# A change to a kernel

A Trainium2 kernel in raw Bass for eight cores. Each change is traced through the code before it is run; then its result is given, and at the end why.

## The inputs

From the reference program:

~~~python
kernel_name = 'mk_hybrid_d1_jaxref_1024_564f90'
~~~

The reference program's inputs, by name, type and shape, before any split over the cores:

~~~text
L0_attn_a_x: float32 [8, 4096, 1024]
L0_attn_a_Wq: float32 [2048, 1024]
L0_attn_a_Wkv_down: float32 [64, 1024]
L0_attn_a_Wk_up: float32 [2048, 64]
L0_attn_a_Wv_up: float32 [2048, 64]
L0_attn_a_Wo: float32 [1024, 2048]
L0_attn_b_q_w: float32 [1024, 1024]
L0_attn_b_q_b: float32 [1024]
L0_attn_b_k_w: float32 [1024, 1024]
L0_attn_b_k_b: float32 [1024]
L0_attn_b_v_w: float32 [1024, 1024]
L0_attn_b_v_b: float32 [1024]
L0_attn_b_out_w: float32 [1024, 1024]
L0_attn_b_out_b: float32 [1024]
L0_attn_b_proj: float32 [256, 64]
L0_attn_b_gamma: float32 [1024]
L0_attn_b_beta: float32 [1024]
L0_ffn_router_indices: int32 [2048, 2]
L0_ffn_routing_weights: float32 [2048, 8]
L0_ffn_gate_up_proj: float32 [8, 1024, 2048]
L0_ffn_gate_up_proj_bias: float32 [8, 2048]
L0_ffn_down_proj: float32 [8, 1024, 1024]
L0_ffn_down_proj_bias: float32 [8, 1024]
~~~

## The kernel

This version passes the check below. Parts that the changes do not touch are left out, as marked.

~~~python
import numpy as np
from contextlib import ExitStack
import concourse.bass as bass
import concourse.mybir as mybir
from concourse.bass_utils import run_bass_kernel_spmd
F32 = mybir.dt.float32
F16 = mybir.dt.float16
I32 = mybir.dt.int32
AX = mybir.AxisListType.X
AF = mybir.ActivationFunctionType
OP = mybir.AluOpType
NCORES = 8
T = 4096
D = 1024
NT = T // 128
A_HEADS = 8
B_HEADS = 16
LN2_EPS = 1e-6
LN_EPS = 1e-5
RSQRT_SEED = 0x5F3759DF
# ... lines 21 to 26 stand in the diff
    ntok, topk = ri.shape
    groups, rows, picks = [], [], []
    for e in range(N_EXP):
        toks = [t for t in range(ntok) if any(int(ri[t, j]) == e for j in range(topk))]
# ... lines 31 to 46 stand in the diff
    GT, groups = rt["GT"], rt["groups"]
    din = lambda n, sh, dt=F32: nc.dram_tensor(n, sh, dt, kind="ExternalInput").ap()
    x_in = din("x", [T, D])
    Wq = din("Wq", [2048, D])
    Wkv = din("Wkv", [64, D])
    Wku = din("Wku", [2048, 64])
    Wvu = din("Wvu", [2048, 64])
    Wo = din("Wo", [D, 2048])
    qw = din("qw", [D, D]); kw = din("kw", [D, D]); vw = din("vw", [D, D]); ow = din("ow", [D, D])
    qbcol = din("qbcol", [128, 8]); kbcol = din("kbcol", [128, 8]); vbcol = din("vbcol", [128, 8])
    ob_rep = din("ob_rep", [128, D])
    gam_rep = din("gam_rep", [128, D]); bet_rep = din("bet_rep", [128, D])
    proj4 = din("proj4", [128, 256])
    W1p = din("W1p", [N_EXP, D, 2048])
    W2 = din("W2", [N_EXP, D, D])
    b1cols = din("b1cols", [128, 16 * N_EXP])
# ... lines 63 to 69 stand in the diff
    xres = dsc("xres", [T, D])
    xnd = dsc("xnd", [2048, D], F16)
    W1c = dsc("W1c", [N_EXP * 1024, 2048], F16)
    W2c = dsc("W2c", [N_EXP * 1024, 1024], F16)
    Bc = dsc("Bc", [4 * 1024, 1024], F16)
    es = ExitStack()
    with es:
        A1 = es.enter_context(nc.sbuf_tensor("A1", [128, 32768], F16))
        A2 = es.enter_context(nc.sbuf_tensor("A2", [128, 24576], F16))
        A3 = es.enter_context(nc.sbuf_tensor("A3", [128, 40960], F16))
        id_sb = es.enter_context(nc.sbuf_tensor("id_sb", [128, 128], F16))
        tri_sb = es.enter_context(nc.sbuf_tensor("tri_sb", [128, 128], F16))
        A4 = es.enter_context(nc.sbuf_tensor("A4", [128, 6656], F16))
        projT2 = es.enter_context(nc.sbuf_tensor("projT2", [128, 256], F16))
        neghalf = es.enter_context(nc.sbuf_tensor("neghalf", [128, 256], F16))
        ones = es.enter_context(nc.sbuf_tensor("ones", [128, 64], F16))
# ... lines 86 to 93 stand in the diff
        rs_a = es.enter_context(nc.sbuf_tensor("rs_a", [128, 2 * 4 * 3], F32))
        scp = [es.enter_context(nc.psum_tensor(f"sc{i}", [128, 1024], F32)) for i in range(2)]
        pv = [es.enter_context(nc.psum_tensor(f"pv{i}", [128, 512], F32)) for i in range(4)]
        pb = [scp[0].ap()[:, 0:512], scp[0].ap()[:, 512:1024], scp[1].ap()[:, 0:512], scp[1].ap()[:, 512:1024],
              pv[0].ap(), pv[1].ap()]
        pt = [pv[2].ap().bitcast(F16), pv[3].ap().bitcast(F16)]
        def v1(ar, c0, cols):
            return ar.ap()[:, c0:c0 + cols]
        def vf(ar, c0, cols_f32):
            return ar.ap().bitcast(F32)[:, c0 // 2:c0 // 2 + cols_f32]
        XT = [[v1(A1, g * 4096 + kc * 512, 512) for kc in range(8)] for g in range(8)]
# ... lines 105 to 129 left out
        aTB = [v1(A1, 16512 + i * 4096, 4096) for i in range(2)]
        stf = [vf(A1, 24704 + j * 520, 260) for j in range(8)]
        st16b = [v1(A1, 28864 + j * 260, 260) for j in range(8)]
        st16r = [v1(A1, 30944 + i * 260, 260) for i in range(2)]
        att = [v1(A1, 31984, 512), v1(A4, 2048, 512)]
        MVB = vf(A1, 32496, 64)
# ... lines 136 to 142 stand in the diff
        vwB = [v1(A2, c * 1024, 1024) for c in range(8)]
        owB = [v1(A2, 8192 + c * 1024, 1024) for c in range(8)]
        gmrf = vf(A2, 16384, 1024)
        btrf = vf(A2, 18432, 1024)
        obrf = vf(A2, 20480, 1024)
        atmB = v1(A2, 22528, 1024)
        atoB = v1(A2, 23552, 512)
        qpT = [v1(A3, i * 2048, 2048) for i in range(2)]
        kpT = [v1(A3, 4096 + i * 2048, 2048) for i in range(2)]
        kpN = [v1(A3, 8192 + i * 2048, 2048) for i in range(2)]
        linB = [[v1(A3, 12288 + (i * 4 + w) * 512, 512) for w in range(2)] for i in range(2)]
        sqB = [[v1(A3, 12288 + (i * 4 + 2 + w) * 512, 512) for w in range(2)] for i in range(2)]
        qwB = [v1(A3, 16384 + c * 1024, 1024) for c in range(8)]
# ... lines 156 to 172 stand in the diff
        sS = [vf(A1, 28800 + i * 1024, 512) for i in range(2)]
        sems = {}
        def S(name):
            if name not in sems:
# ... lines 177 to 187 stand in the diff
        NPAIR = A_HEADS // 2
        NIT = NPAIR * 8
        NPRE = NG + 8 + 2 * NPAIR
        def rows_before(g):
            return 1 + 4 * (g + 1) + max(g - 2, 0)
# ... lines 193 to 223 left out
        NSLOT = 64
        NCH = NSLOT + 8
# ... lines 226 to 233 left out
        for _s in range(NCH):
# ... lines 235 to 249 left out
            if _s + 1 < NSLOT:
                BF += [("f", 6 * (_s + 1) + _i) for _i in range(6)]
        BG_AT = {u: n for n, u in enumerate(BG)}
        BF_AT = {u: n for n, u in enumerate(BF)}
        def norms_of(s):
# ... lines 255 to 261 stand in the diff
            v.tensor_scalar(tt.bitcast(I32), vv.bitcast(I32), 1, None, OP.arith_shift_right).then_inc(S(sem), 1)
            v.wait_ge(S(sem), m + 1)
            v.tensor_scalar(yy.bitcast(I32), tt.bitcast(I32), -1, RSQRT_SEED, OP.mult, OP.add
                            ).then_inc(S(sem), 1)
            v.wait_ge(S(sem), m + 2)
            for r in range(3):
                v.tensor_tensor(tt, yy, yy, OP.mult).then_inc(S(sem), 1)
                v.wait_ge(S(sem), m + 3 * r + 3)
                v.scalar_tensor_tensor(tt, tt, -0.5, vv, OP.mult, OP.mult).then_inc(S(sem), 1)
                v.wait_ge(S(sem), m + 3 * r + 4)
                if r < 2:
                    v.scalar_tensor_tensor(yy, tt, 1.5, yy, OP.add, OP.mult).then_inc(S(sem), 1)
                    v.wait_ge(S(sem), m + 3 * r + 5)
# ... lines 275 to 288 left out
        def gp_rows_ready(g, p):
# ... lines 290 to 293 left out
            if p == 1:
                g.wait_ge(S("b_v"), 2 * NT)
        def gp_rows_in(g, p, u0, u1):
            for u in range(u0, min(u1, GT)):
                if u >= NX:
                    g.wait_ge(S("f_tr"), p * GT + u - NX + 1)
                g.indirect_dma_start(xgS[u % NX], None, xnd, bass.IndirectOffsetOnAxis(idxT.ap()[:, u:u + 1], 0)
                                     ).then_inc(S(f"d_gx{u % NX}"), 16)
        def gp_sums_in(g, p, gi):
            acc = xres if p == 0 else out
# ... lines 304 to 321 stand in the diff
            acc = xres if p == 0 else out
            e, tile0, tiles, n = groups[gi]
# ... lines 324 to 339 stand in the diff
            for dst, w in ((kust, Wku), (vust, Wvu)):
                g.dma_start(out=dst.rearrange("p (c w) -> p c w", c=16),
                            in_=w.rearrange("(c p) w -> c p w", p=128).transpose([1, 0, 2])
                            ).then_inc(S("d_kv"), 16)
            for c in range(16):
                g.dma_start(out=wq_stage[c], in_=Wq[c * 128:(c + 1) * 128, :]).then_inc(S("d_wq"), 16)
            g.wait_ge(S("xb"), NT)
# ... lines 347 to 349 left out
            def root(vv, c0, c1, n):
                yy, tt = yyP[:, c0:c1], ttP[:, c0:c1]
# ... lines 352 to 354 left out
                for r in range(3):
                    g.tensor_tensor(tt, yy, yy, OP.mult).then_inc(S("p_nr"), 1)
                    g.wait_ge(S("p_nr"), 12 * n + 4 * r + 2)
                    g.tensor_tensor(tt, tt, vv, OP.mult).then_inc(S("p_nr"), 1)
                    g.wait_ge(S("p_nr"), 12 * n + 4 * r + 3)
                    g.tensor_scalar(tt, tt, -0.5, 1.5, OP.mult, OP.add).then_inc(S("p_nr"), 1)
                    g.wait_ge(S("p_nr"), 12 * n + 4 * r + 4)
                    if r < 2:
                        g.tensor_tensor(yy, yy, tt, OP.mult).then_inc(S("p_nr"), 1)
                        g.wait_ge(S("p_nr"), 12 * n + 4 * r + 5)
            def rows_root(i):
                g.wait_ge(S("r_ag"), i + 1)
                g.tensor_scalar(vvP[:, 0:1], mvR[:, 1:2], LN_EPS, None, OP.add).then_inc(S("p_vv"), 1)
# ... lines 368 to 373 left out
            for e in range(N_EXP):
                if e >= 2:
                    g.wait_ge(S(f"d_cast{e % 2}"), 96 * (e // 2))
                for dst, src, parts in ((W1c, W1p, 4), (W2c, W2, 2)):
                    rows = D // parts
                    for q in range(parts):
# ... lines 380 to 385 left out
                        g.dma_start(out=dst[e * D + q * rows:e * D + (q + 1) * rows, :],
                                    in_=src[e, q * rows:(q + 1) * rows, :]).then_inc(S(f"d_cast{e % 2}"), 16)
# ... lines 388 to 396 left out
            def prep(i):
                x, r = xoB[i % 3], RB[i % 2]
                g.wait_ge(S(f"d_bo{i % 3}"), 16 * (i // 3 + 1))
                g.wait_ge(S("b_rs"), i + 1)
                if i >= 2:
                    g.wait_ge(S("b_fin"), i - 1)
                g.tensor_scalar(r, x, MVB[:, 2 * i:2 * i + 1], RSB[:, i:i + 1], OP.subtract, OP.mult
                                ).then_inc(S("b_pa"), 1)
                g.wait_ge(S("b_pa"), i + 1)
# ... lines 406 to 416 stand in the diff
                    xin, xout = norms_of(s)
                    lanes = [i for i in range(2) if (xin, xout)[i] is not None]
                    if not lanes:
                        continue
                    c0, c1 = lanes[0], lanes[-1] + 1
                    for i in lanes:
                        if i == 0:
                            g.wait_ge(S("b_agi"), xin + 1)
                            g.tensor_scalar(vvP[:, 0:1], MVB[:, 2 * xin + 1:2 * xin + 2], LN_EPS, None, OP.add
                                            ).then_inc(S("p_vv"), 1)
                        else:
                            g.wait_ge(S("b_ago"), xout + 1)
                            g.tensor_scalar(vvP[:, 1:2], mvO[:, 1:2], LN2_EPS, None, OP.add).then_inc(S("p_vv"), 1)
# ... lines 430 to 433 left out
                    if xin is not None:
                        g.tensor_tensor(RSB[:, xin:xin + 1], yyP[:, 0:1], ttP[:, 0:1], OP.mult).then_inc(S("b_rs"), 1)
                    if xout is not None:
                        if xout > 0:
                            g.wait_ge(S("b_fin"), xout)
                        g.tensor_tensor(rsO, yyP[:, 1:2], ttP[:, 1:2], OP.mult).then_inc(S("b_ro"), 1)
                elif s >= 10 and (s - 10) // 2 < 16:
                    k = (s - 10) // 2
                    g.wait_ge(S("r_ag"), 16 + k + 1)
                    if n > 0 and norms_of(s - 1)[0] is not None:
                        g.wait_ge(S("b_rs"), norms_of(s - 1)[0] + 1)
                    g.tensor_scalar(vvP[:, 0:1], mvR[:, 1:2], LN_EPS, None, OP.add).then_inc(S("p_vv"), 1)
# ... lines 446 to 449 left out
                    g.wait_ge(S("r_xn"), 16 + k)
                    g.tensor_tensor(rsR, yyP[:, 0:1], ttP[:, 0:1], OP.mult).then_inc(S("r_rs"), 1)
            gp_ffn(g, 1)
        def sp_w1(s, p, g, q):
            sl, e = (g + 1) % 2, groups[g][0]
# ... lines 455 to 461 stand in the diff
        def sp_w2(s, p, g):
            e = groups[g][0]
# ... lines 464 to 483 stand in the diff
            s.wait_ge(S("f_tr"), GT)
# ... lines 485 to 499 stand in the diff
                    for q in range(4):
                        sp_w1(s, p, g + 2, q)
                    sp_w2(s, p, g + 2)
# ... lines 503 to 521 stand in the diff
                if i >= 8:
                    s.wait_ge(S("xb"), i - 7)
                s.dma_start(out=xt_n[i % 8], in_=x_in[i * 128:(i + 1) * 128, :]).then_inc(S(f"d_xg{i // 4 % 2}"), 16)
            s.wait_ge(S("pre_pe"), NPRE)
            for i in range(NT + 3):
                if i < NT:
                    if i >= 4:
                        s.wait_ge(S(f"d_st{i % 4}"), 16 * (i // 4))
# ... lines 530 to 540 left out
                if i >= 3:
                    k = i - 3
                    s.wait_ge(S("fil_ev"), FG_AT[("o", k, 1)] + 1)
                    s.dma_start(out=xres[k * 128:(k + 1) * 128, :], in_=xr_n[k % 4]).then_inc(S(f"d_st{k % 4}"), 16)
                    if k < 16:
                        s.wait_ge(S("r_xn"), k + 1)
                        s.dma_start(out=xnd[k * 128:(k + 1) * 128, :], in_=xnB[k % 2]).then_inc(S(f"d_xn{k % 2}"), 16)
            for g in range(min(2, NGRP)):
                sp_b2(s, 0, g)
            for q in range(4):
                s.wait_ge(S(f"d_st{q}"), 16 * 8)
            if NGRP > 1:
                for q in range(2):
                    sp_w1(s, 0, 1, q)
                sp_w2(s, 0, 1)
            sp_ffn(s, 0)
            def xo_in(i):
                if i >= 3:
# ... lines 559 to 571 stand in the diff
                    if i < NT:
                        sp_xi(s, i)
                    if k >= 0:
                        s.wait_ge(S("b_fin"), k + 1)
                        s.dma_start(out=out[k * 128:(k + 1) * 128, :], in_=xoB[k % 3]).then_inc(S(f"d_bst{k % 3}"), 16)
                elif sl >= 11:
                    k = (sl - 11) // 2
                    if k < 16:
                        s.wait_ge(S("r_xn"), 16 + k + 1)
                        s.dma_start(out=xnd[k * 128:(k + 1) * 128, :], in_=xnB[1]).then_inc(S(f"d_xn{k % 2}"), 16)
                    if k + 3 < NT:
                        xo_in(k + 3)
                if sl == NSLOT - 1:
                    s.wait_ge(S("b_qk"), 2 * NSLOT)
                    for q in range(4):
                        sp_w1(s, 1, 0, q)
# ... lines 588 to 604 stand in the diff
                s.wait_ge(S(f"d_bst{q}"), 16 * n_of(q, 3, NT))
            sp_ffn(s, 1)
        def b_bank(t, use):
            n = BG_AT[use]
# ... lines 609 to 642 left out
        def pe_b_v(t, n):
            i, half = n // 2, n % 2
# ... lines 645 to 647 left out
            for kc in range(8):
                mm = t.matmul(bank, xt[:, kc * 512 + (i % 4) * 128:kc * 512 + (i % 4) * 128 + 128],
                              vwB[kc][:, half * 512:(half + 1) * 512], start=(kc == 0), stop=(kc == 7))
            mm.then_inc(S("b_v"), 1)
        def pe_b_qk(t, s, w):
# ... lines 653 to 655 left out
            for kc in range(8):
                mm = t.matmul(bank, (qwB, kwB)[w][kc][:, j * 128:(j + 1) * 128],
                              XTB[b % 2][:, kc * 512:(kc + 1) * 512], start=(kc == 0), stop=(kc == 7))
            mm.then_inc(S("b_qk"), 1)
        def pe_b_feat(t, s, f):
# ... lines 661 to 665 left out
            if f < 4:
# ... lines 667 to 670 left out
                for h in range(2):
                    mm = t.matmul(pair[:, h * 512:(h + 1) * 512], neghalf.ap()[h * 64:(h + 1) * 64, 0:128],
                                  sq[h * 64:(h + 1) * 64, :], start=False, stop=True)
            else:
                for tt in range(2):
                    c0 = ((f - 4) * 2 + tt) * 128
# ... lines 677 to 680 left out
                    for h in range(2):
                        o = h * 512 + tt * 256
                        mm = t.matmul(pair[:, o:o + 256], sq[h * 64:(h + 1) * 64, c0:c0 + 128],
                                      neghalf.ap()[h * 64:(h + 1) * 64, :], start=False, stop=True)
            mm.then_inc(S("b_ft"), 1)
        def pe_b_at(t, s):
            t.wait_ge(S("b_exp"), 6 * s + 4)
            pair = b_pair(t, ("at", s))
            for c in range(4):
                for h in range(2):
                    for mc in range(2):
                        o = mc * 1024 + h * 512 + c * 128
                        mm = t.matmul(pair[:, (c * 2 + h) * 128:(c * 2 + h + 1) * 128], kpT[s % 2][:, o:o + 128],
                                      qpT[s % 2][:, o:o + 128], start=(mc == 0), stop=(mc == 1))
            mm.then_inc(S("b_at"), 1)
        def pe_b_ato(t, s):
            t.wait_ge(S("b_exp"), 6 * s + 4)
            bank = b_bank(t, ("t", s))
            for p in range(2):
                for h in range(2):
                    for mc in range(2):
                        o = mc * 1024 + h * 512 + p * 256
                        mm = t.matmul(bank[:, (p * 2 + h) * 128:(p * 2 + h + 1) * 128], kpT[s % 2][:, o:o + 128],
                                      qpT[s % 2][:, o + 128:o + 256], start=(mc == 0), stop=(mc == 1))
            mm.then_inc(S("b_tt"), 1)
        def pe_b_step(t, s, p):
# ... lines 707 to 709 left out
            if p == 0 or b < 7:
# ... lines 711 to 713 left out
                for h in range(2):
                    for mc in range(2):
                        for c in (2 * p, 2 * p + 1):
                            v0 = c * 1040 + (2 * j + h) * 65
                            o = h * 1024 + c * 256 + mc * 128
                            mm = t.matmul(pv[3].ap()[:, (h * 2 + mc) * 65:(h * 2 + mc + 1) * 65],
# ... lines 720 to 734 left out
            for c in (2 * p, 2 * p + 1):
                for h in range(2):
# ... lines 737 to 745 left out
                    for i, (lhs, rhs) in enumerate(parts):
                        mm = t.matmul(pv[2].ap()[:, o:o + 65], lhs, rhs, start=(i == 0), stop=(i == len(parts) - 1))
# ... lines 748 to 754 left out
        def pe_b_out(t, n):
            i, half = n // 2, n % 2
# ... lines 757 to 759 left out
            for j in range(8):
                o = j * 512 + (i % 4) * 128
                mm = t.matmul(bank, aTB[b % 2][:, o:o + 128], owB[j][:, half * 512:(half + 1) * 512],
                              start=(j == 0), stop=(j == 7))
            mm.then_inc(S("b_o"), 1)
        def pe_ffn_rows_in(t, p, g):
            for u in range(groups[g][1], groups[g][1] + groups[g][2]):
                t.wait_ge(S(f"d_gx{u % NX}"), 16 * (p * n_of(u % NX, NX, GT) + u // NX + 1))
                if p * GT + u >= 2:
                    t.wait_ge(S("f_tev"), p * GT + u - 1)
# ... lines 770 to 774 left out
        def pe_ffn(t, p):
            for g, (e, tile0, tiles, n) in enumerate(groups):
                sl = (g + 1) % 2
                t.wait_ge(S(f"d_w1{sl}"), 64 * (p * n_of((sl + 1) % 2, 2, NGRP) + g // 2 + 1))
                t.wait_ge(S("f_tev"), p * GT + tile0 + tiles)
                for j in range(8):
                    q = p * NJ + 8 * g + j
                    if p == 1 and g == 0 and NSLOT - 7 + j < 2 * NT:
                        pe_b_out(t, NSLOT - 7 + j)
                    for half in range(2):
# ... lines 785 to 792 stand in the diff
                    pe_ffn_rows_in(t, p, g + 1)
                t.wait_ge(S(f"d_w2{g % 2}"), 16 * (p * n_of(g % 2, 2, NGRP) + g // 2 + 1))
                t.wait_ge(S("f_i"), p * NJ + 8 * (g + 1))
                if p == 1 and g == 0:
                    t.wait_ge(S("b_res"), 2 * NT)
                for tt in range(tiles):
                    m = min(128, n - tt * 128)
                    for half in range(2):
                        x = p * ND + 2 * (tile0 + tt) + half
                        if x >= 2:
# ... lines 803 to 809 stand in the diff
            t.wait_ge(S("d_bv"), 32)
            for i in range(4):
                pe_b_x(t, i)
                pe_b_v(t, 2 * i)
# ... lines 814 to 821 left out
            for half in range(2):
                bank = b_bank(t, ("b", half))
                for kc in range(8):
                    mm = t.matmul(bank, vbx[:, kc * 128:(kc + 1) * 128], owB[kc][:, half * 512:(half + 1) * 512],
                                  start=(kc == 0), stop=(kc == 7))
                mm.then_inc(S("b_ob"), 1)
# ... lines 828 to 867 left out
        def pe_program(t):
# ... lines 869 to 887 left out
            def latent(g, n):
                t.wait_ge(S("ptn_ev"), rows_before(g))
                bank = pre_fill(t, n)
                for kc in range(8):
                    mm = t.matmul(bank, wkv2[:, kc * 128:(kc + 1) * 128], XT[g][kc],
# ... lines 893 to 902 left out
            for g in range(NG + 2):
# ... lines 904 to 911 left out
                if g == 4:
                    t.wait_ge(S("d_wq"), 256)
                    for kc in range(8):
                        bank = pre_fill(t, n)
                        for h in range(A_HEADS):
                            for m in range(2):
                                mm = t.matmul(bank[:, h * 64:(h + 1) * 64],
# ... lines 919 to 924 left out
                    for qb in range(2):
                        for j in range(NPAIR):
                            bank = pre_fill(t, n)
                            for kc in range(8):
                                mm = t.matmul(bank, GTh[kc][:, j * 128:(j + 1) * 128], XT[qb][kc],
# ... lines 930 to 935 left out
            def scores(x):
# ... lines 937 to 942 left out
                for hh in range(2):
                    r0 = hh * 64
                    mm = t.matmul(scp[x % 2].ap()[:, hh * 512:(hh + 1) * 512],
# ... lines 946 to 948 left out
            def piece(group, i):
# ... lines 950 to 954 left out
                if kind == "q":
                    mm = t.matmul(bank, GTh[i][:, b * 128:(b + 1) * 128], XT[a][i], start=(i == 0), stop=(i == 7))
                elif kind == "w":
                    t.wait_ge(S("d_wo"), 128)
                    for rr in range(8):
                        mm = t.transpose(bank.bitcast(F16)[:, rr * 128:(rr + 1) * 128],
                                         wo_stage[rr][:, a * 128:(a + 1) * 128], id_sb.ap())
                elif kind == "m":
# ... lines 963 to 966 left out
                    mm = t.matmul(bank[hh * 64:(hh + 1) * 64, :], vust[:, c * 64:(c + 1) * 64],
# ... lines 968 to 1069 left out
        def act_b_exp(a, s, f):
# ... lines 1071 to 1077 left out
            if f < 4:
                dst = (qpT if f < 2 else kpT)[s % 2][:, (f % 2) * 1024:(f % 2 + 1) * 1024]
            else:
                dst = kpN[s % 2].rearrange("p (h x) -> p h x", h=2)[:, :, (f - 4) * 512:(f - 3) * 512]
                src = src.rearrange("p (h x) -> p h x", h=2)
# ... lines 1083 to 1088 left out
        def act_b_state(a, s, p):
# ... lines 1090 to 1093 left out
            if p == 1:
                a.wait_ge(S("b_num"), 2 * s + 1)
                dst = st16b[j]
            else:
                if s >= 2:
                    a.wait_ge(S("b_num"), 2 * s - 2)
                dst = st16r[s % 2]
# ... lines 1101 to 1202 left out
        def dve_ffn(v, p):
            v.wait_ge(S("d_b1"), 16 * (p + 1))
            up = b1c.rearrange("p (e x) -> p e x", e=N_EXP)[:, :, 8:16]
            v.tensor_scalar(up, up, 1.0, None, OP.add).then_inc(S("f_b1"), 1)
            v.wait_ge(S("f_b1"), p + 1)
            for g, (e, tile0, tiles, n) in enumerate(groups):
                if g >= 2:
                    v.wait_ge(S("f_dn"), p * ND + 2 * (groups[g - 2][1] + groups[g - 2][2]))
                for j in range(9):
                    q = p * NJ + 8 * g + j
                    if j < 8:
# ... lines 1214 to 1217 left out
                        v.tensor_scalar(gS[q % 2][:, 0:n], scp[q % 2].ap()[:, 0:n],
                                        b1c[:, bg:bg + 1], 7.0, OP.add, OP.min).then_inc(S("f_g"), 1)
                        v.wait_ge(S("f_up"), q + 1)
                        v.tensor_scalar(uS[q % 2][:, 0:n], scp[q % 2].ap()[:, 512:512 + n],
                                        b1c[:, bu:bu + 1], 8.0, OP.add, OP.min).then_inc(S("f_u"), 1)
                    if j > 0:
                        v.wait_ge(S("f_s"), q)
                        z = sS[(q - 1) % 2][:, 0:n]
                        v.tensor_tensor(z, gS[(q - 1) % 2][:, 0:n], z, OP.mult).then_inc(S("f_t"), 1)
                        v.wait_ge(S("f_t"), q)
                        v.wait_ge(S("f_u"), q)
                        v.scalar_tensor_tensor(ITT[g % 2][:, (j - 1) * 512:(j - 1) * 512 + n],
                                               uS[(q - 1) % 2][:, 0:n], -6.0, z, OP.max, OP.mult
                                               ).then_inc(S("f_i"), 1)
                    if p == 1 and g == 0:
                        dve_b_slot(v, NSLOT + 1 + j)
                v.wait_ge(S(f"d_b2{g % 2}"), 16 * (p * n_of(g % 2, 2, NGRP) + g // 2 + 1))
                for tt in range(tiles):
# ... lines 1236 to 1242 stand in the diff
                        x = xaS[tt][0:m, half * 512:(half + 1) * 512]
                        v.wait_ge(S("f_dn"), p * ND + 2 * u + half + 1)
                        v.scalar_tensor_tensor(x, pv[half].ap()[0:m, :], w, x, OP.mult, OP.add
                                               ).then_inc(S("f_dev"), 1)
        def dve_b_stats(v, src, bn, mv, sem, ag, n):
            for half in range(2):
                op = v.bn_stats(bn[:, half * 6:half * 6 + 6], src[:, half * 512:(half + 1) * 512])
            op.then_inc(S(sem), 1)
            v.wait_ge(S(sem), n)
# ... lines 1252 to 1258 stand in the diff
                v.wait_ge(S("b_ro"), i)
            dve_b_stats(v, RB[i % 2], bnO, mvO, "b_bno", "b_ago", i + 1)
        def dve_b_apply(v, i):
# ... lines 1262 to 1277 stand in the diff
            v.scalar_tensor_tensor(r, r, mvO[:, 0:1], gmrf, OP.subtract, OP.mult).then_inc(S("b_gm"), 1)
        def dve_b_final(v, i):
            r, x = RB[i % 2], xoB[i % 3]
            v.wait_ge(S("b_gm"), i + 1)
            v.wait_ge(S("b_ro"), i + 1)
            v.wait_ge(S("b_pr"), i + 1)
            v.scalar_tensor_tensor(x, r, rsO, x, OP.mult, OP.add).then_inc(S("b_fin"), 1)
# ... lines 1285 to 1287 left out
        def dve_b_rows_out(v, i):
            v.wait_ge(S("r_rs"), 16 + i + 1)
            v.wait_ge(S(f"d_xn{(i + 1) % 2}"), 16 * (8 + (i + 1) // 2))
            v.tensor_scalar(xnB[1], xoB[i % 3], mvR[:, 0:1], rsR, OP.subtract, OP.mult).then_inc(S("r_xn"), 1)
        def dve_b_lin(v, s, w):
            v.wait_ge(S("b_qk"), 2 * s + w + 1)
            if s >= 2:
                v.wait_ge(S("b_ft"), 6 * (s - 2) + (2 if w == 0 else 6))
            v.tensor_scalar(linB[s % 2][w], pv[BG_AT[("qk"[w], s)] % 2].ap(), 0.125,
                            (qb8, kb8)[w].ap()[:, s % 8:s % 8 + 1], OP.mult, OP.add).then_inc(S("b_lin"), 1)
        def dve_b_mask(v, s):
            v.wait_ge(S("b_at"), s + 1)
            if s >= 1:
                v.wait_ge(S("b_num"), 2 * s)
            v.tensor_tensor(atmB.rearrange("p (x w) -> p x w", x=8),
                            scp[BF_AT[("at", s)] % 2].ap().rearrange("p (x w) -> p x w", x=8),
                            tri_sb.ap().unsqueeze(1).to_broadcast([128, 8, 128]), OP.mult).then_inc(S("b_atm"), 1)
# ... lines 1305 to 1325 left out
        def dve_b_res(v, n):
            i, half = n // 2, n % 2
# ... lines 1328 to 1331 left out
        def dve_b_slot(v, s):
            live, proj, odd = s < NSLOT, s + 2 < NSLOT, s % 2 == 1
            tile, rows = norms_of(s - (1 - s % 2))
            done = (s - 10) // 2 if not odd and 10 <= s <= NCH else None
            if s == 0:
                tile, rows = None, None
# ... lines 1338 to 1358 left out
            if odd and rows is not None:
                dve_b_out(v, rows)
            if done is not None and done < 16:
                dve_b_rows(v, done)
            if live:
# ... lines 1364 to 1388 stand in the diff
        def dve_program(v):
            v.wait_ge(S("d_const"), 112)
            v.tensor_copy(projT2.ap()[:, :], pstage).then_inc(S("pre"), 1)
# ... lines 1392 to 1398 stand in the diff
                o = g % 2
                v.wait_ge(S(f"d_xg{o}"), 64 * (g // 2 + 1))
                for q in range(4):
                    for half in range(2):
                        c0 = (o * 4 + q) * 12 + half * 6
                        op = v.bn_stats(st_a.ap()[:, c0:c0 + 6],
# ... lines 1405 to 1407 left out
                for q in range(4):
                    c0 = (o * 4 + q) * 12
# ... lines 1410 to 1412 left out
                var = mv_a.ap()[:, o * 8:o * 8 + 8].rearrange("p (q w) -> p q w", w=2)[:, :, 1]
# ... lines 1414 to 1435 left out
            def add(x):
# ... lines 1437 to 1441 left out
                    v.tensor_tensor(r, expS[(x - 1) % NXP], expS[x % NXP], OP.add).then_inc(S("es"), 1)
                else:
                    v.wait_ge(S("es"), adds_with(x) - 1)
                    v.tensor_tensor(r, r, expS[x % NXP], OP.add).then_inc(S("es"), 1)
# ... lines 1446 to 1480 left out
            for it in range(NIT + 1):
                at, ends, n = fill_at(it) if it < NIT else [], {}, 0
# ... lines 1483 to 1540 left out
        np.concatenate([b1[e].reshape(16, 128).T for e in range(N_EXP)], axis=1))
# ... lines 1542 to 1546 left out
def kernel(**inputs):
    rt, cm = prep_inputs(inputs)
    nc, es = build_program(rt)
# ... lines 1550 to 1558 left out
~~~

## The check

Each version is built for the chip and then run in the instruction-level simulator with its race detector on. The run must end, and the outputs must be finite and agree with the reference within bounds. A version can fail by a data race, a semaphore race, a deadlock, NaN or inf, wrong values, a read of memory that it has not written, or a refusal by the build. The simulator fills memory that was never written with NaN and refuses most reads of bytes that still belong to an earlier tile.

## Change 1, to the kernel above

~~~diff
--- before.py
+++ after.py
@@ -21,6 +21,8 @@
 N_EXP = 8
 EXP_SHIFT = -1.3862943611198906
 MAXG = 512
+def whole_rows(m):
+    return m // 16 * 16 - 16 * (m % 16 == 1)
 def build_routing(router_indices, routing_weights):
     ri = np.asarray(router_indices)
     rw = np.asarray(routing_weights)
@@ -31,16 +33,23 @@
         parts = -(-len(toks) // MAXG)
         for q in range(parts):
             a, b = len(toks) * q // parts, len(toks) * (q + 1) // parts
-            tile0, n = len(rows) // 128, b - a
-            rows += toks[a:b] + [0] * (-n % 128)
-            picks += [[int(ri[t, j]) == e for j in range(topk)] for t in toks[a:b]] + [[False] * topk] * (-n % 128)
+            part = toks[a:b] + toks[b - 1:b] * ((b - a) % 128 == 1)
+            tile0, n = len(rows) // 128, len(part)
+            rows += part + [0] * (-n % 128)
+            picks += [[int(ri[t, j]) == e for j in range(topk)] for t in part] + [[False] * topk] * (-n % 128)
             groups.append((e, tile0, -(-n // 128), n))
     GT = len(rows) // 128
     idx = np.asarray(rows, dtype=np.int32)
+    last = np.zeros((128, GT), dtype=np.int32)
+    for e, tile0, tiles, n in groups:
+        for tt in range(tiles):
+            m = min(128, n - tt * 128)
+            a, at = whole_rows(m), (tile0 + tt) * 128
+            last[0:m - a, tile0 + tt] = idx[at + a:at + m]
     wall = np.take_along_axis(rw, ri, axis=1).astype(np.float32)[idx]
     wtok = np.where(np.asarray(picks, dtype=bool), wall, np.float32(0))
     wtok = wtok.reshape(GT, 128, topk).transpose(1, 2, 0).reshape(128, -1)
-    return dict(GT=GT, groups=groups, idx=np.ascontiguousarray(idx.reshape(GT, 128).T),
+    return dict(GT=GT, groups=groups, idx=np.ascontiguousarray(np.concatenate([idx.reshape(GT, 128).T, last], axis=1)),
                 wtok=np.ascontiguousarray(wtok))
 def build_program(rt):
     nc = bass.Bass("TRN2", target_bir_lowering=False)
@@ -63,7 +72,7 @@
     b2rep = din("b2rep", [N_EXP, 128, D])
     identity = din("identity", [128, 128], F16)
     trimask = din("trimask", [128, 128], F16)
-    idx_in = din("idx", [128, GT], I32)
+    idx_in = din("idx", [128, 2 * GT], I32)
     wtok_in = din("wtok", [128, 2 * GT])
     out = nc.dram_tensor("out", [T, D], F32, kind="ExternalOutput").ap()
     dsc = lambda n, sh, dt=F32: nc.dram_tensor(n, sh, dt, kind="Internal").ap()
@@ -86,8 +95,7 @@
         qb8 = es.enter_context(nc.sbuf_tensor("qb8", [128, 8], F32))
         kb8 = es.enter_context(nc.sbuf_tensor("kb8", [128, 8], F32))
         vbc = es.enter_context(nc.sbuf_tensor("vbc", [128, 8], F32))
-        idxT = es.enter_context(nc.sbuf_tensor("idxT", [128, GT], I32))
-        wtk = es.enter_context(nc.sbuf_tensor("wtk", [128, 2 * GT], F32))
+        idxT = es.enter_context(nc.sbuf_tensor("idxT", [128, 2 * GT], I32))
         wts = es.enter_context(nc.sbuf_tensor("wts", [128, GT], F32))
         st_a = es.enter_context(nc.sbuf_tensor("st_a", [128, 2 * 4 * 12], F32))
         mv_a = es.enter_context(nc.sbuf_tensor("mv_a", [128, 2 * 4 * 2], F32))
@@ -136,7 +144,7 @@
         RSB = vf(A1, 32624, 32)
         bnI, bnO, bnR = [st_a.ap()[:, i:i + 12] for i in (0, 12, 24)]
         mvO, mvR = [st_a.ap()[:, i:i + 2] for i in (36, 38)]
-        vvB, yyB, ttB = [st_a.ap()[:, i:i + 1] for i in (40, 41, 42)]
+        vvB, yyB, ttB = [st_a.ap()[:, i:i + 2] for i in (52, 54, 56)]
         vvP, yyP, ttP = [st_a.ap()[:, i:i + 2] for i in (44, 46, 48)]
         rsO, rsR = [st_a.ap()[:, i:i + 1] for i in (50, 51)]
         rcB = [vf(A1, 32752 + 8 * i, 4) for i in range(2)]
@@ -156,17 +164,19 @@
         kwB = [v1(A3, 24576 + c * 1024, 1024) for c in range(8)]
         xiB = [vf(A3, 32768 + i * 2048, 1024) for i in range(2)]
         xoB = [vf(A3, 36864, 1024), vf(A3, 38912, 1024), xiB[1]]
+        xfB = xiB + xoB[0:2]
         xnB = [v1(A4, i * 1024, 1024) for i in range(2)]
         RB = [vf(A4, 2560 + i * 2048, 1024) for i in range(2)]
         vbx = v1(A4, 4608, 1024)
-        W1S = [v1(A1, 0, 16384), v1(A3, 16384, 16384)]
-        W2S = [v1(A2, 8192 + i * 8192, 8192) for i in range(2)]
-        b2S = [vf(A2, 4096 + i * 2048, 1024) for i in range(2)]
+        W1H = [[[v1(A1, 0, 8192), v1(A1, 8192, 8192)], [v1(A3, 16384, 8192), v1(A3, 24576, 8192)]],
+               [[v1(A1, 0, 8192), v1(A2, 8192, 8192)], [v1(A3, 16384, 8192), v1(A3, 24576, 8192)]]]
+        W2S = [[v1(A2, 8192, 8192), v1(A2, 16384, 8192)], [v1(A1, 8192, 8192), v1(A2, 16384, 8192)]]
+        b2S = [[vf(A4, 2560 + i * 2048, 1024) for i in range(2)], [vf(A2, 4096 + i * 2048, 1024) for i in range(2)]]
         xgS = [v1(A2, i * 1024, 1024) for i in range(4)] + [v1(A4, i * 1024, 1024) for i in range(2)]
         NX = len(xgS)
         XgT = [v1(A3, i * 4096, 4096) for i in range(2)]
         ITT = [v1(A3, 8192, 4096), v1(A3, 32768, 4096)]
-        xaS = [vf(A1, 16384 + i * 2048, 1024) for i in range(4)]
+        xaS = [vf(A1, 16512 + i * 2048, 1024) for i in range(2)] + [vf(A3, 12288 + i * 2048, 1024) for i in range(2)]
         b1c = vf(A4, 2048, 128)
         gS = [vf(A1, 24704 + i * 1024, 512) for i in range(2)]
         uS = [vf(A1, 26752 + i * 1024, 512) for i in range(2)]
@@ -177,11 +187,17 @@
                 sems[name] = es.enter_context(nc.semaphore(name))
             return sems[name]
         pstage = vf(A1, 32256, 256)
+        wtk = vf(A1, 31744, 2 * GT)
         NGRP = len(groups)
         NJ = NGRP * 8
         ND = 2 * GT
         def tiles_before(tt, g):
             return sum(groups[i][2] > tt for i in range(g))
+        def scatter_parts(m):
+            a = whole_rows(m)
+            return [(r0, r1) for r0, r1 in ((0, a), (a, m)) if r1 > r0]
+        def scatters_before(tt, g):
+            return sum(len(scatter_parts(min(128, groups[i][3] - tt * 128))) for i in range(g) if groups[i][2] > tt)
         def n_of(slot, mod, total):
             return len(range(slot, total, mod))
         NG = NT // 4
@@ -255,7 +271,7 @@
             i, k = (s + 11) // 2, (s - 9) // 2
             return (i if i < NT else None, k if 0 <= k < NT else None)
         def xi_at(i):
-            return (i % 2, i // 2 + 1) if i < 6 else (0, i - 2)
+            return (i % 4, i // 4 + 1) if i < 6 else (0, i - 3)
         def kv_before(s):
             return 2 * s if s <= TAIL else 2 * TAIL + (s - TAIL)
         def dve_rsqrt(v, sem, m, vv, yy, tt):
@@ -304,18 +320,18 @@
             e, tile0, tiles, n = groups[gi]
             if gi > 0:
                 for tt in range(groups[gi - 1][2]):
-                    g.wait_ge(S(f"d_sc{tt}"), 16 * (p * tiles_before(tt, NGRP) + tiles_before(tt, gi)))
+                    g.wait_ge(S(f"d_sc{tt}"), 16 * (p * scatters_before(tt, NGRP) + scatters_before(tt, gi)))
             elif p == 0:
                 for q in range(4):
-                    g.wait_ge(S(f"d_st{q}"), 16 * 8)
+                    g.wait_ge(S(f"d_st{q}"), 16 * 4)
             else:
                 for q in range(3):
-                    g.wait_ge(S(f"d_bst{q}"), 16 * n_of(q, 3, NT))
-                g.wait_ge(S("b_num"), 2 * NSLOT)
-                g.wait_ge(S("b_o"), 2 * NT)
+                    g.wait_ge(S(f"d_bst{q}"), 16 * n_of(q, 3, 16))
+                g.wait_ge(S("b_o"), 2 * NT - 8)
+                g.wait_ge(S("b_ft"), 6 * NSLOT)
             for tt in range(tiles):
-                m = min(128, n - tt * 128)
-                g.indirect_dma_start(xaS[tt][0:m, :], None, acc,
+                m = -(-min(128, n - tt * 128) // 16) * 16
+                g.indirect_dma_start(xaS[tt][0:m, :], None, acc[0:2048, :],
                                      bass.IndirectOffsetOnAxis(idxT.ap()[0:m, tile0 + tt:tile0 + tt + 1], 0)
                                      ).then_inc(S(f"d_xa{tt}"), 16)
         def gp_sums_out(g, p, gi):
@@ -324,16 +340,19 @@
             for tt in range(tiles):
                 m = min(128, n - tt * 128)
                 g.wait_ge(S("f_dev"), p * ND + 2 * (tile0 + tt) + 2)
-                g.indirect_dma_start(acc, bass.IndirectOffsetOnAxis(idxT.ap()[0:m, tile0 + tt:tile0 + tt + 1], 0),
-                                     xaS[tt][0:m, :], None).then_inc(S(f"d_sc{tt}"), 16)
+                for r0, r1 in scatter_parts(m):
+                    c = tile0 + tt if r0 == 0 and r1 % 16 == 0 else GT + tile0 + tt
+                    g.indirect_dma_start(acc[0:2048, :],
+                                         bass.IndirectOffsetOnAxis(idxT.ap()[0:r1 - r0, c:c + 1], 0),
+                                         xaS[tt][r0:r1, :], None).then_inc(S(f"d_sc{tt}"), 16)
+        def gp_next_rows(g, p, gi):
+            if gi < NGRP:
+                gp_rows_in(g, p, max(NX, groups[gi][1]), groups[gi][1] + groups[gi][2])
         def gp_ffn(g, p):
-            u = NX
             for gi in range(NGRP):
-                if gi + 1 < NGRP:
-                    end = groups[gi + 1][1] + groups[gi + 1][2]
-                    gp_rows_in(g, p, u, end)
-                    u = max(u, end)
-                gp_sums_in(g, p, gi)
+                if p == 0 or gi > 0:
+                    gp_next_rows(g, p, gi + 1)
+                    gp_sums_in(g, p, gi)
                 gp_sums_out(g, p, gi)
         def gp_program(g):
             g.dma_start(out=kvst[0:64, :], in_=Wkv).then_inc(S("d_kv"), 16)
@@ -406,11 +425,16 @@
                 g.tensor_tensor(r, r, obrf, OP.add).then_inc(S("b_pb"), 1)
                 g.tensor_tensor(x, x, btrf, OP.add).then_inc(S("b_pr"), 1)
             g.wait_ge(S("b_obf"), 2)
+            g.wait_ge(S("d_gb"), 32)
             n, nv = 16, 16
             for s in range(1, NCH + 1):
                 if s == 58:
                     gp_rows_ready(g, 1)
                     gp_rows_in(g, 1, 0, NX)
+                elif s == NSLOT:
+                    gp_sums_in(g, 1, 0)
+                elif s == NSLOT + 4:
+                    gp_next_rows(g, 1, 1)
                 if s % 2 == 1:
                     if s >= 7 and (s - 7) // 2 < NT:
                         prep((s - 7) // 2)
@@ -455,7 +479,7 @@
             s.wait_ge(S(f"d_cast{e % 2}"), 96 * (e // 2 + 1))
             if g >= 2:
                 s.wait_ge(S("f_up"), p * NJ + 8 * (g - 1))
-            s.dma_start(out=W1S[sl].rearrange("p (k w) -> p k w", k=8)[:, 2 * q:2 * q + 2, :],
+            s.dma_start(out=W1H[p][sl][q // 2].rearrange("p (k w) -> p k w", k=4)[:, 2 * (q % 2):2 * (q % 2) + 2, :],
                         in_=W1c.rearrange("(a p) w -> a p w", p=128)[
                             groups[g][0] * 8 + 2 * q:groups[g][0] * 8 + 2 * q + 2, :, :].transpose([1, 0, 2])
                         ).then_inc(S(f"d_w1{sl}"), 16)
@@ -464,20 +488,22 @@
             s.wait_ge(S(f"d_cast{e % 2}"), 96 * (e // 2 + 1))
             if g >= 2:
                 s.wait_ge(S("f_dn"), p * ND + 2 * (groups[g - 2][1] + groups[g - 2][2]))
-            s.dma_start(out=W2S[g % 2].rearrange("p (k w) -> p k w", k=8),
+            s.dma_start(out=W2S[p][g % 2].rearrange("p (k w) -> p k w", k=8),
                         in_=W2c.rearrange("(a p) w -> a p w", p=128)[
                             groups[g][0] * 8:groups[g][0] * 8 + 8, :, :].transpose([1, 0, 2])
                         ).then_inc(S(f"d_w2{g % 2}"), 16)
         def sp_b2(s, p, g):
             if g >= 2:
                 s.wait_ge(S("f_dev"), p * ND + 2 * (groups[g - 2][1] + groups[g - 2][2]))
-            s.dma_start(out=b2S[g % 2], in_=b2rep[groups[g][0], :, :]).then_inc(S(f"d_b2{g % 2}"), 16)
+            s.dma_start(out=b2S[p][g % 2], in_=b2rep[groups[g][0], :, :]).then_inc(S(f"d_b2{g % 2}"), 16)
         def sp_bw(s, i, dst, c0, c1, sem):
             s.dma_start(out=dst.rearrange("p (k w) -> p k w", w=1024),
                         in_=Bc.rearrange("(a p) w -> a p w", p=128)[i * 8 + c0:i * 8 + c1, :, :].transpose([1, 0, 2])
                         ).then_inc(S(sem), 16)
         def sp_bw_in(s):
             s.wait_ge(S("d_castb"), 128)
+            sp_bw(s, 2, v1(A2, 4096, 4096), 4, 8, "d_bv")
+            s.dma_start(out=vbc.ap()[:, :], in_=vbcol).then_inc(S("d_bc"), 16)
             s.wait_ge(S("f_up"), NJ - 8 if NGRP % 2 == 0 else NJ)
             sp_bw(s, 0, v1(A3, 16384, 8192), 0, 8, "d_bqk")
             sp_bw(s, 1, v1(A3, 24576, 8192), 0, 8, "d_bqk")
@@ -485,15 +511,9 @@
             sp_bw(s, 2, v1(A2, 0, 4096), 0, 4, "d_bv")
             s.wait_ge(S("f_dn"), 2 * groups[NGRP - 1][1] if NGRP % 2 == 0 else ND)
             sp_bw(s, 3, v1(A2, 8192, 8192), 0, 8, "d_bow")
-        def sp_b_consts(s):
-            s.dma_start(out=vbc.ap()[:, :], in_=vbcol).then_inc(S("d_bc"), 16)
-            s.wait_ge(S("f_dev"), ND)
-            sp_bw(s, 2, v1(A2, 4096, 4096), 4, 8, "d_bv")
-            for dst, src in ((obrf, ob_rep), (gmrf, gam_rep), (btrf, bet_rep)):
-                s.dma_start(out=dst, in_=src).then_inc(S("d_bc"), 16)
         def sp_sums_done(s, p):
             for tt in range(4):
-                s.wait_ge(S(f"d_sc{tt}"), 16 * (p + 1) * tiles_before(tt, NGRP))
+                s.wait_ge(S(f"d_sc{tt}"), 16 * (p + 1) * scatters_before(tt, NGRP))
         def sp_ffn(s, p):
             for g in range(NGRP):
                 if g + 2 < NGRP:
@@ -503,19 +523,17 @@
                     sp_b2(s, p, g + 2)
                 elif g + 1 == NGRP and p == 0:
                     sp_bw_in(s)
-            if p == 0:
-                sp_b_consts(s)
             sp_sums_done(s, p)
         def sp_xi(s, i):
-            if i >= 6:
+            if i >= 7:
                 s.wait_ge(S("b_xn"), i)
-            elif i >= 2:
-                s.wait_ge(S("b_xn"), i - 1)
-            s.dma_start(out=xiB[xi_at(i)[0]], in_=xres[i * 128:(i + 1) * 128, :]).then_inc(S(f"d_bx{xi_at(i)[0]}"), 16)
+            elif i >= 4:
+                s.wait_ge(S("b_xn"), (1, 2, 5)[i - 4])
+            s.dma_start(out=xfB[xi_at(i)[0]], in_=xres[i * 128:(i + 1) * 128, :]).then_inc(S(f"d_bx{xi_at(i)[0]}"), 16)
         def sp_program(s):
             for dst, src in ((id_sb.ap()[:, :], identity), (tri_sb.ap()[:, :], trimask),
                              (qb8.ap()[:, :], qbcol), (kb8.ap()[:, :], kbcol), (idxT.ap()[:, :], idx_in),
-                             (wtk.ap()[:, :], wtok_in)):
+                             (wtk, wtok_in)):
                 s.dma_start(out=dst, in_=src).then_inc(S("d_const"), 16)
             s.dma_start(out=pstage, in_=proj4).then_inc(S("d_const"), 16)
             for i in range(NT):
@@ -559,13 +577,18 @@
                     s.wait_ge(S(f"d_bst{i % 3}"), 16 * (i // 3))
                     if i - 3 < 16:
                         s.wait_ge(S("r_xn"), 16 + i - 2)
-                elif i == 2:
-                    s.wait_ge(S("b_xn"), 6)
+                else:
+                    s.wait_ge(S("b_xn"), (3, 4, 6)[i])
                 s.dma_start(out=xoB[i % 3], in_=xres[i * 128:(i + 1) * 128, :]).then_inc(S(f"d_bo{i % 3}"), 16)
-            for i in range(7):
+            for i in range(4):
+                sp_xi(s, i)
+            s.dma_start(out=obrf, in_=ob_rep).then_inc(S("d_bc"), 16)
+            for i in range(4, 7):
                 sp_xi(s, i)
             for i in range(3):
                 xo_in(i)
+            for dst, src in ((gmrf, gam_rep), (btrf, bet_rep)):
+                s.dma_start(out=dst, in_=src).then_inc(S("d_gb"), 16)
             for sl in range(2, NCH + 1):
                 if sl % 2 == 0:
                     i, k = (sl + 12) // 2, (sl - 10) // 2
@@ -588,17 +611,19 @@
                 if sl == NSLOT + 1:
                     s.wait_ge(S("b_tr"), NSLOT)
                     s.dma_start(out=b1c, in_=b1cols).then_inc(S("d_b1"), 16)
+                    s.wait_ge(S("b_num"), 2 * NSLOT)
+                    sp_w2(s, 1, 0)
                     if NGRP > 1:
-                        s.wait_ge(S("b_num"), 2 * NSLOT)
-                        for q in range(4):
+                        for q in range(2):
                             sp_w1(s, 1, 1, q)
                 if sl == NSLOT + 3:
                     s.wait_ge(S("b_v"), 2 * NT)
                     for g in range(min(2, NGRP)):
                         sp_b2(s, 1, g)
-                if sl == NCH - 1:
+                if sl == NCH - 1 and NGRP > 1:
                     s.wait_ge(S("b_o"), 2 * NT)
-                    sp_w2(s, 1, 0)
+                    for q in range(2, 4):
+                        sp_w1(s, 1, 1, q)
             if NGRP > 1:
                 sp_w2(s, 1, 1)
             for q in range(3):
@@ -785,8 +810,9 @@
                         if q >= 2:
                             t.wait_ge(S(("f_g", "f_u")[half]), q - 1)
                         for k in range(8):
-                            c0 = k * 2048 + j * 256 + half * 128
-                            mm = t.matmul(scp[q % 2].ap()[:, half * 512:half * 512 + n], W1S[sl][:, c0:c0 + 128],
+                            c0 = (k % 4) * 2048 + j * 256 + half * 128
+                            mm = t.matmul(scp[q % 2].ap()[:, half * 512:half * 512 + n],
+                                          W1H[p][sl][k // 4][:, c0:c0 + 128],
                                           XgT[g % 2][:, k * 512:k * 512 + n], start=(k == 0), stop=(k == 7))
                         mm.then_inc(S(("f_gt", "f_up")[half]), 1)
                 if g + 1 < NGRP:
@@ -803,7 +829,7 @@
                             t.wait_ge(S("f_dev"), x - 1)
                         for k in range(8):
                             mm = t.matmul(pv[half].ap()[0:m, :], ITT[g % 2][:, k * 512 + tt * 128:k * 512 + tt * 128 + m],
-                                          W2S[g % 2][:, k * 1024 + half * 512:k * 1024 + (half + 1) * 512],
+                                          W2S[p][g % 2][:, k * 1024 + half * 512:k * 1024 + (half + 1) * 512],
                                           start=(k == 0), stop=(k == 7))
                         mm.then_inc(S("f_dn"), 1)
         def pe_b(t):
@@ -1236,7 +1262,7 @@
                     u, m = tile0 + tt, min(128, n - tt * 128)
                     w = wts.ap()[0:m, u:u + 1]
                     v.wait_ge(S(f"d_xa{tt}"), 16 * (p * tiles_before(tt, NGRP) + tiles_before(tt, g + 1)))
-                    v.scalar_tensor_tensor(xaS[tt][0:m, :], b2S[g % 2][0:m, :], w, xaS[tt][0:m, :], OP.mult, OP.add
+                    v.scalar_tensor_tensor(xaS[tt][0:m, :], b2S[p][g % 2][0:m, :], w, xaS[tt][0:m, :], OP.mult, OP.add
                                            ).then_inc(S("f_b2"), 1)
                     v.wait_ge(S("f_b2"), p * GT + u + 1)
                     for half in range(2):
@@ -1252,7 +1278,7 @@
             v.bn_aggr(mv, bn).then_inc(S(ag), 1)
         def dve_b_in(v, i):
             v.wait_ge(S(f"d_bx{xi_at(i)[0]}"), 16 * xi_at(i)[1])
-            dve_b_stats(v, xiB[xi_at(i)[0]], bnI, MVB[:, 2 * i:2 * i + 2], "b_bni", "b_agi", i + 1)
+            dve_b_stats(v, xfB[xi_at(i)[0]], bnI, MVB[:, 2 * i:2 * i + 2], "b_bni", "b_agi", i + 1)
         def dve_b_out(v, i):
             v.wait_ge(S("b_res"), 2 * i + 2)
             if i > 0:
@@ -1262,16 +1288,20 @@
             v.wait_ge(S("b_rs"), i + 1)
             if i >= 1:
                 v.wait_ge(S("b_xt"), i)
-            v.tensor_scalar(xnB[0], xiB[xi_at(i)[0]], MVB[:, 2 * i:2 * i + 1], RSB[:, i:i + 1],
+            v.tensor_scalar(xnB[0], xfB[xi_at(i)[0]], MVB[:, 2 * i:2 * i + 1], RSB[:, i:i + 1],
                             OP.subtract, OP.mult).then_inc(S("b_xn"), 1)
-        def dve_b_first(v, i):
-            dve_b_in(v, i)
-            v.wait_ge(S("b_agi"), i + 1)
-            v.tensor_scalar(vvB, MVB[:, 2 * i + 1:2 * i + 2], LN_EPS, None, OP.add).then_inc(S("b_vv"), 1)
-            v.wait_ge(S("b_vv"), i + 1)
-            dve_rsqrt(v, "b_nr", 10 * i, vvB, yyB, ttB)
-            v.scalar_tensor_tensor(RSB[:, i:i + 1], ttB, 1.5, yyB, OP.add, OP.mult).then_inc(S("b_rs"), 1)
-            dve_b_apply(v, i)
+        def dve_b_first(v, i, n, k):
+            for q in range(i, i + n):
+                dve_b_in(v, q)
+            v.wait_ge(S("b_agi"), i + n)
+            var = MVB.rearrange("p (t w) -> p t w", w=2)[:, i:i + n, 1]
+            vv, yy, tt = vvB[:, 0:n], yyB[:, 0:n], ttB[:, 0:n]
+            v.tensor_scalar(vv, var, LN_EPS, None, OP.add).then_inc(S("b_vv"), 1)
+            v.wait_ge(S("b_vv"), k + 1)
+            dve_rsqrt(v, "b_nr", 10 * k, vv, yy, tt)
+            v.scalar_tensor_tensor(RSB[:, i:i + n], tt, 1.5, yy, OP.add, OP.mult).then_inc(S("b_rs"), n)
+            for q in range(i, i + n):
+                dve_b_apply(v, q)
         def dve_b_gamma(v, i):
             r = RB[i % 2]
             v.wait_ge(S("b_ago"), i + 1)
@@ -1364,25 +1394,26 @@
                 dve_b_sum(v, s, 1)
                 dve_b_attn(v, s, 1)
         def dve_b(v):
-            dve_b_first(v, 0)
-            v.wait_ge(S("d_bc"), 64)
             for j in range(8):
                 op = v.memset(stf[j], 0.0)
             op.then_inc(S("b_z"), 1)
             for i in range(2):
                 v.memset(vB[i].rearrange("p (x w) -> p x w", w=65)[:, :, 64:65], 1.0).then_inc(S("b_one"), 1)
+            v.wait_ge(S("d_bc"), 16)
             v.tensor_copy(vbx.rearrange("p (k w) -> p k w", k=8),
                           vbc.ap().unsqueeze(2).to_broadcast([128, 8, 128])).then_inc(S("b_vbx"), 1)
-            for i in range(1, 5):
-                dve_b_first(v, i)
+            dve_b_first(v, 0, 2, 0)
+            dve_b_first(v, 2, 2, 1)
+            dve_b_first(v, 4, 1, 2)
             for s in range(2):
                 for w in range(2):
                     dve_b_lin(v, s, w)
+            v.wait_ge(S("d_bc"), 32)
             for half in range(2):
                 v.wait_ge(S("b_ob"), half + 1)
                 o = obrf[:, half * 512:(half + 1) * 512]
                 v.tensor_tensor(o, pv[BG_AT[("b", half)] % 2].ap(), o, OP.add).then_inc(S("b_obf"), 1)
-            dve_b_first(v, 5)
+            dve_b_first(v, 5, 1, 3)
             v.wait_ge(S("b_z"), 1)
             for s in range(NSLOT + 1):
                 dve_b_slot(v, s)
@@ -1392,7 +1423,7 @@
             v.memset(neghalf.ap()[:, :], -0.5).then_inc(S("pre"), 1)
             v.tensor_scalar_mul(qb8.ap()[:, :], qb8.ap()[:, :], 0.125).then_inc(S("pre"), 1)
             v.tensor_scalar_mul(kb8.ap()[:, :], kb8.ap()[:, :], 0.125).then_inc(S("pre"), 1)
-            v.tensor_tensor(wts.ap()[:, :], wtk.ap()[:, 0:GT], wtk.ap()[:, GT:2 * GT], OP.add).then_inc(S("pre"), 1)
+            v.tensor_tensor(wts.ap()[:, :], wtk[:, 0:GT], wtk[:, GT:2 * GT], OP.add).then_inc(S("pre"), 1)
             v.wait_ge(S("pre"), 5)
             v.memset(ones.ap()[:, :], 1.0).then_inc(S("ones_a"), 1)
             def stats(g):
~~~

### Trace

1. The diff, hunk by hunk.
- `whole_rows`, `build_routing`: a repeated last row when a part has length 1 mod 128; `idx` gains GT columns from `last`.
- `idx_in`, `idxT` become [128, 2*GT]; `wtk` moves to A1 31744.
- `vvB, yyB, ttB` become two columns wide, at st_a 52/54/56.
- `xfB` has four slots; `W1H`, `W2S`, `b2S` are per pass; `xaS` moves to A1 16512 and A3 12288.
- `scatter_parts`, `scatters_before`, `xi_at`: counts and slots.
- `gp_sums_in`, `gp_sums_out`, `gp_next_rows`, `gp_ffn`: weaker waits on d_st, d_bst, b_o and b_ft; `acc[0:2048, :]`; split scatters.
- `gp_program`: waits on d_gb; the pass-1 prefetch sits at s == 64 and 68.
- `sp_bw_in` takes half of vw and `vbc`; `sp_b_consts` is removed; obrf goes on d_bc, gmrf and btrf on d_gb.
- `sp_xi`, `xo_in` and the pass-1 weight loads have new waits.
- `dve_b_first` handles n tiles; `dve_b` waits d_bc at 16 and then 32.

2. Routing. For m = 17, `whole_rows` gives 16 - 16 = 0, so the parts are (0,17). For m = 33 it gives 16, parts (0,16) and (16,33). For m = 128 it gives (0,128). m = 1 would give -16, but `(b - a) % 128 == 1` adds a row, so the last tile has m = 2, parts (0,2). A tail uses column GT + tile, filled by `last[0:m - a, ...]`. The repeated token gathers the same row and adds the same weighted value, so both writes carry equal data. This closes.

3. d_sc counts. `scatters_before` sums the parts, and the next gather waits for the exact total before more scatters are issued. `sp_sums_done` uses the same count. The gather rounds m up to 16; padding indices are 0, a valid row. d_xa still gets one increment of 16 per tile. This closes.

4. `wtk` and `pstage`. `wtk` takes 4*GT F16 columns from 31744; `pstage` starts at 32256, which leaves room for GT up to 128. XT[7][6] shares those bytes. DVE reads `wtk` for wts as the fifth "pre" increment and then waits `S("pre"), 5` before any statistics. Seven DMAs give d_const 112. This closes as far as the printed lines go.

5. `xfB`. Tiles 0..3 go to slots 0..3, tile 4 to (0,2), tile 5 to (1,2), tile 6 to (0,3), tile 7 to (0,4). Loads 4, 5, 6 wait b_xn 1, 2, 5, which are the applies of tiles 0, 1, 4. xoB[0] and xoB[1] replace tiles 2 and 3 after b_xn 3 and 4; xoB[2] replaces tile 5 after 6. Every overwrite has its reader behind it.

6. Pass-1 prefetch at gp s = 64. xaS[0..1] is A1 16512..20608, exactly aTB[0], last read for tiles 24..27; `b_o >= 56` covers n = 0..55. xaS[2..3] is linB/sqB, last read by PE; `b_ft >= 384` covers slot 63. Does this deadlock? At s = 63 gp already took norm 27, which needs `b_res` 56, so b_o 56 is behind it. At s = 68, group 1 ends at tile 8 at most, needing f_tr GT+2, two transposes of group 0's rows. No cycle appears. d_bst counts 6, 5, 5 cover stores 0..15.

7. Pass-0 gather. The wait falls from d_st 128 to 64, so only tiles 0..15 are known stored. xaS[1] reaches column 20608, 128 columns into XT[5] (from 20480). Could a q piece of block 5 still read it? The order of those pieces and the waits in `gp_rows_ready` for p = 0 are left out; for u >= 6 gp also waits f_tr. The suspicion stays open and is not relied on.

8. Weights. Pass-0 `b2S` sits at A4 2560..6656, above xgS and b1c, so vw's second half may land in A2 4096..8192 early. `vbx` is written by DVE after its own b2S reads. W1H[1][0] second half is A2 8192, owB, loaded after `b_o` 64. W2S[1][0] is A1 8192, loaded after `b_num` 128. W1H column `(k % 4) * 2048` matches halves of 8192.

9. gmrf and btrf. gp waits d_gb 32 before prep. SP issues them after `xo_in(2)`, which waits b_xn 6; DVE reaches that through `b_obf`, which needs PE and d_bc but not gp. No cycle.

10. `dve_b_first`. Calls (0,2,0), (2,2,1), (4,1,2), (5,1,3): b_nr base 10*k matches ten increments per `dve_rsqrt`; b_rs rises 2, 4, 5, 6. One instruction does `.then_inc(S("b_rs"), n)` with n = 2. The Trainium skill overview says compute semaphores increment by 1. Whether the builder refuses 2 is not shown, so this is a possible refusal only.

11. d_bc. In `sp_bw_in` SP issues `s.dma_start(out=vbc.ap()[:, :], in_=vbcol).then_inc(S("d_bc"), 16)`. Later, after `sp_xi` 0..3, it issues `s.dma_start(out=obrf, in_=ob_rep).then_inc(S("d_bc"), 16)`. DVE waits `S("d_bc"), 16`, reads vbc, and later waits 32. Before the change the only wait was 64, the sum of all four DMAs, so no increment could stand in for another. Now 16 is a partial sum of two DMAs.

12. Is obrf's DMA ordered after vbc's completion or after the DVE wait? SP between them waits f_up, f_dn and d_sc; those lead to PE, to gp scatters and to DVE's f_dev in `dve_ffn`, before `dve_b` begins. `sp_xi` 0..3 has no wait, since its waits start at i >= 4. No printed SP line waits d_bc. Being on one SP queue does not help: the DMA page of the Trainium skill says completion is not FIFO per issuing engine, and that two DMAs in flight on one semaphore can meet a wait before the first has landed. So obrf's engine increments can make up the 16 that DVE takes for vbc.

13. Could the time gap make it harmless? In time vbc very likely lands first, but nothing orders it. Some other semaphores with several users are gated: the casts of expert e >= 2 wait `96 * (e // 2)` first, d_st waits for the earlier store, and d_bx0 reloads follow b_xn. d_bc, waited at the partial count 16, lacks such a gate.

14. Weighing. The pass-0 gather in step 7 and the increment of 2 in step 10 depend on unseen lines or builder behaviour. The d_bc wait at 16 is exposed on every schedule to two unordered increments, and is the fault the printed lines establish. The forecast is a semaphore race on d_bc; a refusal of the increment by 2 or a data race ranks below.

Verdict before the run: it fails with a semaphore race (chance of passing: 33 in 100).

### Result

The version failed with a data race.

~~~text
RaceCondition: Single-core race (core 0)
WRITE(xres) without proper synchronization with prior op READ(xres) that updates d_xa3 to 112, but this WRITE only waited on d_xa3 >= 96. Both are SDMA packets (numbered per (queue, engine) ring, over the whole run, in the order their producers registered them): prior is packet #171 on SWDGE queue 0 (qPoolDynamic) engine 13; current is packet #172 on SWDGE queue 0 (qPoolDynamic) engine 0: different SDMA engines of one queue, and nothing but a waited semaphore orders packets across engines. Remedy: wait the earlier DMA's semaphore before issuing the later one, or keep every packet of one destin [cut]
Prior Instruction I-913 :  PL DMACopy out=[dt.float32@A3_set+7168:[[20480, 96], [1, 1024]]] in=[dt.float32@xres_set:[[1024, 2048], [1, 1024]], dt.int32@idxT_set+27:[[64, 96], [1, 1]], R[Pool_last_index]] queue=qPoolDynamic mode=Copy oob_is_err=True cce_op=AluOpType.bypass single_packet=False ant_dge_precooked=False  update:S[d_xa3]+=16
Current Instruction I-916 :  PL DMACopy out=[dt.float32@xres_set:[[1024, 2048], [1, 1024]]] in=[dt.float32@A1_set+8256:[[16384, 128], [1, 1024]], dt.int32@idxT_set+24:[[64, 128], [1, 1]], R[Pool_last_index]] queue=qPoolDynamic mode=Copy oob_is_err=True cce_op=AluOpType.bypass single_packet=False ant_dge_precooked=False  update:S[d_sc0]+=16
~~~

## Trying a fix

The message pairs a read of xres by the 96-row gather of column 27 into xaS[3] with the scatter of column 24, tile 0 of the same group. That scatter waits f_dev, whose DVE chain waits d_xa0 for this group; d_xa3 is known only to 96, not 112. The tokens of a group are distinct, so exact gathers had no overlap. The line `m = -(-min(128, n - tt * 128) // 16) * 16` now also gathers padding rows, whose index is 0, likely token 0, which tile 0 scatters. A repair must give padding a row that only its own tile writes. Repeating the last token does so in both passes and keeps the rounding. Separately, step 12's ungated d_bc increment is mended by a wait on SP.

~~~diff
--- before.py
+++ after.py
@@ -36,5 +36,5 @@
             part = toks[a:b] + toks[b - 1:b] * ((b - a) % 128 == 1)
             tile0, n = len(rows) // 128, len(part)
-            rows += part + [0] * (-n % 128)
+            rows += part + part[-1:] * (-n % 128)
             picks += [[int(ri[t, j]) == e for j in range(topk)] for t in part] + [[False] * topk] * (-n % 128)
             groups.append((e, tile0, -(-n // 128), n))
@@ -583,4 +583,5 @@
             for i in range(4):
                 sp_xi(s, i)
+            s.wait_ge(S("d_bc"), 16)
             s.dma_start(out=obrf, in_=ob_rep).then_inc(S("d_bc"), 16)
             for i in range(4, 7):
~~~

Padding lies only in the last tile of a part, and its gather now reads a row that only that tile scatters, after f_dev and so after its own d_xa wait. Weights of padding stay zero and counts are unchanged. The d_bc wait follows the vbc DMA that feeds it, so it adds no cycle. The remaining risk is a fault later in the run, in the moved buffers or the earlier pass-1 gathers, which the first stop hid. Chance of passing: 73 in 100.

The patched version failed with a data race.

~~~text
RaceCondition: Single-core race (core 0)
WRITE(st_a) without proper synchronization with prior op READ(st_a) which is DVE instruction #1557, but this WRITE is only synchronized with DVE instructions through #1556.
Prior Instruction I-39698 : DVE BNStatsAggregate out=[dt.float32@A1_set+16248:[[16384, 128], [1, 2]]] in=[dt.float32@st_a_set:[[96, 128], [1, 12]]]  update:S[b_agi]++1
Current Instruction I-39700 : DVE BNStats out=[dt.float32@st_a_set:[[96, 128], [1, 6]]] in=[dt.float32@A3_set+17408:[[20480, 128], [1, 512]]] 
~~~

### A second try, on top of the first

The first fault is gone: the run no longer stops at xres, and a fault it hid now shows. The prior operation is the `bn_aggr` into A1_set+16248, which is MVB for tile 0; it reads bnI, the first twelve columns of st_a. The current `bn_stats` writes bnI from A3_set+17408, xiB[1], so tile 1. `dve_b_stats` waits its statistics semaphore before `bn_aggr`, but not the aggregate's own b_agi. Before change 1 each `dve_b_first` waited b_agi before the next tile. Its new loop calls `dve_b_in` twice and waits b_agi only afterwards, so nothing closes instruction #1557 before bnI is rewritten. A repair must wait b_agi between the tiles. Moving that wait into the loop serves both two-tile calls and leaves the batched root intact.

~~~diff
--- before.py
+++ after.py
@@ -1295,5 +1295,5 @@
             for q in range(i, i + n):
                 dve_b_in(v, q)
-            v.wait_ge(S("b_agi"), i + n)
+                v.wait_ge(S("b_agi"), q + 1)
             var = MVB.rearrange("p (t w) -> p t w", w=2)[:, i:i + n, 1]
             vv, yy, tt = vvB[:, 0:n], yyB[:, 0:n], ttB[:, 0:n]
~~~

Each tile's aggregate is waited before bnI is rewritten, and after the loop the count equals i + n, so the variance read remains covered. The producer is the preceding instruction on the same engine, so no deadlock arises. The applies wait b_rs and b_xt, and the root waits b_nr after each step. Later slots and the pass-1 buffers have not yet been reached by a run, and a further hidden fault there is the main risk. Chance of passing: 70 in 100.

The patched version passed the check.

The run passed and confirms both messages gone; it was not run on a chip. The patch cures both faults. No run tested the `d_bc` wait alone, and it also holds SP's later loads. "A repair must give padding a row that only its own tile writes" is too strong: waiting every tile's `d_xa` before the scatters would also order them. "A repair must wait b_agi between the tiles" too: a second `bnI` would serve.

## Why change 1 failed

For the first fault the deciding rule is the message's: only a waited semaphore orders packets on different engines. The DMA page of the Trainium skill agrees that nothing orders DMAs across the 16 engines. In the old kernel the gather took exactly m rows, and one group's tiles hold different tokens, so no such wait was needed.

With `part[-1:]` the padding reads the last token of its own tile, whose scatter follows its gather through `d_xa` and `f_dev`. Only the checker objects to the unpatched padding read: DVE uses `xaS[tt][0:m]` and the scatter stops at m, so the stale padding values are never used.

For the second fault the rule is the detector's: on VectorE a later instruction's rewrite counts as ordered after a read only when that read's completion follows from a wait or an explicit drain. The old kernel had that wait in each one-tile call of `dve_b_first`, since `b_agi` came before the variance was used.

The trace in hindsight. Step 3 closed too early: "padding indices are 0, a valid row" is true, but the step checked counts and bounds, not which other DMA writes row 0. Setting `gp_sums_out` and its single wait on `f_dev` beside a token 0 in a group's first tile shows the unordered pair.

Step 10 counted `b_nr` and `b_rs` but not the reuse of `bnI`: two calls of `dve_b_in` in a row were the second fault. Its doubt about the increment closes, because the build took the increment of n and the run passed.

Steps 11 to 13 named a partial wait on `d_bc` shared by two DMAs. That doubt is sound by the DMA page, but no message reported it: the first failure came in pass 0, earlier, and the patched version gates the second DMA. The forecast of a semaphore race was therefore not what the run met. Step 7's doubt about the earlier pass-0 gather drew no message in the passing run.

To carry over. When an indirect gather is rounded up over padding indices, treat the padding rows as real reads and check which scatter may write the row they name before that gather's semaphore is waited. When a one-item routine becomes a loop, check which wait between items had protected its scratch buffer.
